# A change to a kernel

A Trainium2 kernel in raw Bass. Each change is traced through the code before it is run; then its result is given, and at the end why.

## The inputs

From the reference program:

~~~python
kernel_name = 'mk_seq_preln_d1_jaxref_r4_6215c9'
~~~

The reference program's inputs, by name, type and shape:

~~~text
L0_attn_x: float32 [8, 1024, 256]
L0_attn_in_proj_w: float32 [1024, 256]
L0_attn_conv_w: float32 [512, 512, 4]
L0_attn_conv_b: float32 [512]
L0_attn_dt_w: float32 [512, 512]
L0_attn_dt_b: float32 [512]
L0_attn_A_log: float32 [512, 16]
L0_attn_D: float32 [512]
L0_attn_B_w: float32 [16, 512]
L0_attn_C_w: float32 [16, 512]
L0_attn_out_w: float32 [256, 512]
L0_ffn_gate_w: float32 [8, 256]
L0_ffn_w_gate: float32 [8, 256, 352]
L0_ffn_w_up: float32 [8, 256, 352]
L0_ffn_w_down: float32 [8, 352, 256]
L0_ffn_sw_gate: float32 [256, 352]
L0_ffn_sw_up: float32 [256, 352]
L0_ffn_sw_down: float32 [352, 256]
L0_ffn_shared_gate_w: float32 [1, 256]
~~~

## The kernel

This version passes the check below. Parts that the changes do not touch are left out, as marked.

~~~python
from contextlib import ExitStack
import concourse.bass as bass
from concourse import mybir
F32 = mybir.dt.float32
F32R = mybir.dt.float32r
I32 = mybir.dt.int32
U32 = mybir.dt.uint32
ALU = mybir.AluOpType
ACT = mybir.ActivationFunctionType
AX = mybir.AxisListType
BATCH, SEQ, DM = 8, 1024, 256
DI, NS, TAPS = 512, 16, 4
EXPERTS, HID = 8, 352
TOK = BATCH * SEQ
P = 128
TC = 256
CHUNKS = TOK // TC
PER_SEQ = SEQ // TC
NT = TC // P
KM = DM // P
KD = DI // P
# ... lines 22 to 26 left out
TILE = TC
CAP = TOK + TILE
TILES = TOK * PICKS // TILE + EXPERTS
XG_ROWS = EXPERTS * CAP + TILE
OUT_ROWS = TOK + TILE
HALO = TAPS - 1
NEAR = 4
PIECES = NS // NEAR
THRING = 2 * HB
VRING = 8
RING = 4
# ... lines 38 to 44 stand in the diff
CLIP_EXP = 0.006737946999085467
EVACS, PROJ_USES, POST_USES = 4, 8, 6
HEAD = 1
class Chunk:
    def __init__(self, quad, pos):
        self.quad, self.pos = quad, pos
        self.par = pos % 2
        self.pair = quad * 2 + pos // 2
        self.index = quad * 4 + pos
    def plus(self, n):
        k = self.pos + n
        return Chunk(self.quad + k // 4, k % 4)
    def fixed(self):
        return isinstance(self.index, int)
def wait(eng, sem, value):
    if not isinstance(value, int) or value > 0:
        eng.wait_ge(sem, value)
# ... lines 62 to 64 left out
def pool_products(n):
    return sum(1 for m in BY_POOL if m < n)
# ... lines 67 to 70 left out
def build(nc, x, wx, wconv, wz, wdt, wbc, wout, conv_b, dt_b, d_skip, a_log, wgate, wgu, wd, out):
# ... lines 72 to 74 left out
    b_scratch = nc.dram_tensor("b_scratch", [2, 2 * NS, TC], F32, kind="Internal").ap()
    ctx = ExitStack()
    with ctx:
        def sb(name, shape, dt=F32):
            return ctx.enter_context(nc.sbuf_tensor(name, shape, dt))
        def sem(name):
            return ctx.enter_context(nc.semaphore(name))
        w_gu = sb("w_gu", [P, KM, 2 * HID])
        w_dn = sb("w_dn", [P, HB, DM])
        w_conv = [sb(f"w_conv{i}", [P, TAPS, KM, DI], F32R) for i in range(2)]
        w_z = [sb(f"w_z{i}", [P, KM, DI], F32R) for i in range(2)]
        w_dt = sb("w_dt", [P, KD, DI])
        w_bc = sb("w_bc", [P, KD, 2 * NS])
        w_out = sb("w_out", [P, KD, DM])
        w_rt = sb("w_rt", [P, KM, FFNS])
        ident = sb("ident", [P, P])
        diag_d = sb("diag_d", [P, KD, P])
        vec = sb("vec", [P, 3, KD])
# ... lines 93 to 98 stand in the diff
        ones = sb("ones", [P, P])
        zeros = sb("zeros", [P, NT, ROW])
        step_i = sb("step_i", [P, TILES], I32)
        step_f = sb("step_f", [P, TILES])
        eps_col = sb("eps_col", [P, 1])
        neg_half = sb("neg_half", [P, NT])
        iota_i = sb("iota_i", [P, EXPERTS], I32)
        half_b = sb("half_b", [P, KD])
        two_col = sb("two_col", [P, 1])
        chunk_col = sb("chunk_col", [P, 1])
# ... lines 109 to 118 left out
        xnT = [sb(f"xnT{i}", [P, KM, HALO + TC], F32R) for i in range(2)]
        uT = [sb(f"uT{i}", [P, KD, TC]) for i in range(2)]
        b_row = sb("b_row", [2 * NS, TC])
        dtu = sb("dtu", [P, KD, TC])
        zs = [sb(f"zs{i}", [P, NT, DI]) for i in range(2)]
        y_tok = sb("y_tok", [P, NT, DI])
        b_all = [sb(f"b_all{i}", [P, NEAR, TC]) for i in range(2)]
        c_all = [sb(f"c_all{i}", [P, NEAR, TC]) for i in range(PIECES)]
        room = sb("room", [P, VRING + RING + 2, KD, TC])
        v = [room[:, i, :, :] for i in range(VRING)]
# ... lines 129 to 134 stand in the diff
        o_mv = sb("o_mv", [P, NT, 2])
        o_var = sb("o_var", [P, NT])
        o_rstd = sb("o_rstd", [P, NT])
        o_shift = sb("o_shift", [P, NT])
        xn2 = [sb(f"xn2_{i}", [P, NT, ROW]) for i in range(2)]
        xn2T = sb("xn2T", [P, KM, TC])
        lg = sb("lg", [P, NT, FFNS])
        top = sb("top", [P, NT, 8])
        top_i = sb("top_i", [P, NT, 8], U32)
        r_exp = sb("r_exp", [P, 2, NT])
# ... lines 145 to 163 left out
        assert max(2 * sum(k * n for _, k, n in parts), KD * (TAPS * DI + DM) + KM * DI) <= (VRING + RING + 2) * KD * TC
        late = room[:, :, :, :].rearrange("p r b t -> p (r b t)")
# ... lines 166 to 176 left out
        raw_z = late[:, KD * (TAPS * DI + DM):KD * (TAPS * DI + DM) + KM * DI].rearrange("p (k i) -> p k i", k=KM)
        raw_conv = late[:, 0:KD * TAPS * DI].rearrange("p (m t j) -> p m t j", m=KD, t=TAPS)
        raw_x = late[:, KD * TAPS * DI:KD * (TAPS * DI + DM)].rearrange("p (m i) -> p m i", m=KD)
        ids = [sb(f"ids{i}", [P, NT], U32) for i in range(4)]
        wts = [sb(f"wts{i}", [P, NT]) for i in range(4)]
        hid = sb("hid", [P, THRING, TC])
# ... lines 183 to 193 left out
        tap_loaded = [sem(f"tap_loaded{t}") for t in range(TAPS)]
# ... lines 195 to 198 left out
        comp_mm = sem("comp_mm")
        comp_done = sem("comp_done")
        low_done = sem("low_done")
# ... lines 202 to 205 left out
        c_loaded = [sem(f"c_loaded{i}") for i in range(PIECES)]
        pool_product = sem("pool_product")
        dve_product = sem("dve_product")
        dve_kept = sem("dve_kept")
# ... lines 210 to 216 left out
        evac = sem("evac")
        b_ready = sem("b_ready")
        zt_ready = sem("zt_ready")
        zs_done = sem("zs_done")
        sig_ready = sem("sig_ready")
        dt_ready = sem("dt_ready")
        dtu_ready = sem("dtu_ready")
        da_ready = sem("da_ready")
        v_mul = sem("v_mul")
        v_ready = sem("v_ready")
# ... lines 227 to 232 stand in the diff
        o_free = sem("o_free")
        post_step = sem("post_step")
        o_var_ready = sem("o_var_ready")
        o_rstd_ready = sem("o_rstd_ready")
        xn2_ready = sem("xn2_ready")
        top_ready = sem("top_ready")
        hot_ready = sem("hot_ready")
        dest_f_ready = sem("dest_f_ready")
        lg_done = sem("lg_done")
        r_den_ready = sem("r_den_ready")
# ... lines 243 to 268 left out
        RSTD_STEPS = 4
        NORM_STEPS = NT + NT - 1
        POST_STEPS = 1 + NT + (NT - 1) + (NT - 1) + NT + 2
        EARLY_LOADS, SMALL_LOADS = 7, 4
        def v_slot(n, h):
            return v_bank[(2 * n + h) % V_BANKS]
        def halves(c, n):
            return (c.index * NS + n) * 2
        def products(c, n):
            return c.index * len(BY_POOL) + pool_products(n), (c.index * dve_products(NS) + dve_products(n)) * 2
# ... lines 279 to 284 stand in the diff
                return c, (k - V_BANKS) // 2, (k - V_BANKS) % 2
            last = [m for m in range(2 * NS) if m % V_BANKS == k][-1]
            return c.plus(-1), last // 2, last % 2
        def hid_slot(c, u):
            return (u + c.par * UNITS) % THRING
        def run(body):
            body.start()
            c0 = Chunk(0, 0)
            body(c0, None, c0.plus(1), c0.plus(2))
            for n in range(1, 4):
                c = c0.plus(n)
                body(c, c.plus(-1), c.plus(1), c.plus(2))
            with body.eng.Fori(1, CHUNKS // 4 - 1) as i:
                for n in range(4):
                    c = Chunk(i, n)
                    body(c, c.plus(-1), c.plus(1), c.plus(2))
            for n in range(CHUNKS - 4, CHUNKS + 1):
                c = c0.plus(n)
                body(c if n < CHUNKS else None, c.plus(-1), c.plus(1) if n + 1 < CHUNKS else None,
                     c.plus(2) if n + 2 < CHUNKS else None)
            body.before_tiles()
            for pos in range(4):
                body.tile(Chunk(0, pos), False)
            with body.eng.Fori(1, TILES // 4 - 1) as i:
                for pos in range(4):
                    body.tile(Chunk(i, pos), False)
            for pos in range(4):
                body.tile(Chunk(TILES // 4 - 1, pos), pos == 3)
        def counted(t):
            return Chunk(t.quad + CHUNKS // 4, t.pos)
        def late_of(post):
            return None if not post or (post.fixed() and post.index == 0) else post.plus(-1)
        LAST = Chunk(0, 0).plus(CHUNKS - 1)
# ... lines 318 to 322 left out
        def _(sp):
            def sp_wait(sem_, value):
                wait(sp, sem_, value)
                sp.sem_inc(sp_settled, 1)
            def load_x(c):
                sp_wait(pr_ready, c.plus(-2).index * PROJ_USES + 1)
# ... lines 329 to 332 left out
            def write_b(c):
                sp_wait(b_ready, c.index + 1)
                sp_wait(b_loaded[0], c.plus(-1).index * 32)
                sp_wait(b_loaded[1], c.plus(-1).index * 32)
                for p in range(PIECES):
                    sp_wait(c_loaded[p], c.plus(-1).index * 16)
                sp.dma_start(b_scratch[c.par, :, :], b_row[:, :]).then_inc(b_written, 16)
            def load_b(c, p):
                sp_wait(b_written, c.index * 16 + 16)
                sp_wait(v_mul, c.index * NS + NEAR * (p - 1))
                src = b_scratch[c.par, NEAR * p:NEAR * (p + 1), :].rearrange("n t -> (n t)") \
# ... lines 344 to 346 left out
            def load_c(c, p):
                sp_wait(b_written, c.index * 16 + 16)
                by_pool, by_dve = products(c.plus(-1), NEAR * (p + 1))
                if BY_POOL:
                    sp_wait(pool_product, by_pool)
                sp_wait(dve_product, by_dve)
                src = b_scratch[c.par, NS + NEAR * p:NS + NEAR * (p + 1), :].rearrange("n t -> (n t)") \
# ... lines 354 to 358 left out
            class Body(Phases):
                eng = sp
                def start(self):
# ... lines 362 to 364 left out
                    for t in range(TAPS):
# ... lines 366 to 383 left out
                    for p in range(PIECES - 1):
                        load_c(Chunk(0, 0), p)
                def __call__(self, scan, post, proj, norm):
                    if norm:
                        load_x(norm)
                    if scan:
                        load_c(scan, PIECES - 1)
                        load_b(scan, 2)
                        load_b(scan, 3)
                    if late_of(post):
                        store(late_of(post))
                    if scan:
                        load_res(scan)
                    if proj:
                        write_b(proj)
                        load_b(proj, 0)
                        load_b(proj, 1)
                        for p in range(PIECES - 1):
                            load_c(proj, p)
# ... lines 403 to 417 left out
                def tile(self, t, last):
# ... lines 419 to 422 left out
                    if not last:
                        self.load_tokens(t.plus(1))
# ... lines 425 to 433 left out
        def _(pe):
# ... lines 435 to 439 left out
            def proj_norm(c):
                pe.wait_ge(xn_ready, c.index * NT + NT)
                wait(pe, zs_done, c.index * NT - 1)
                transposes(pr_bank[0], [x_in[c.par][:, k, b * P:(b + 1) * P] for b in range(KM) for k in range(NT)]) \
                    .then_inc(pr_ready, 1)
            def proj_conv(c, half, j):
                pe.wait_ge(evac, c.index * EVACS + 1)
                wait(pe, zs_done, c.index * NT)
                if half == 0 and j == 0:
                    wait(pe, h_ready, units_out(c.plus(-3), 1))
                if half == 1 and j == 0:
                    wait(pe, mix_done, c.index - 2 + HEAD)
                col = (2 * half + j) * P
                for x_part, w_part in PASSES:
                    if x_part:
                        pe.wait_ge(xn_low, c.index + 1)
                    for n, (t, b) in enumerate((t, b) for t in range(TAPS) for b in range(KM)):
                        last = mm(pr_bank[1 - half][:, j * TC:(j + 1) * TC], w_conv[w_part][:, t, b, col:col + P],
                                  xnT[x_part][:, b, t:t + TC], start=(n == 0 and (x_part, w_part) == PASSES[0]),
                                  stop=(n == TAPS * KM - 1 and (x_part, w_part) == PASSES[-1]))
                if j == 1:
                    last.then_inc(pr_ready, 1)
            def proj_dt(c, half):
                pe.wait_ge(evac, c.index * EVACS + 3 + half)
                for j in range(2):
                    col = (2 * half + j) * P
                    for b in range(KD):
                        last = mm(pr_bank[half][:, j * TC:(j + 1) * TC], w_dt[:, b, col:col + P],
                                  uT[c.par][:, b, :], start=(b == 0), stop=(b == KD - 1))
                last.then_inc(pr_ready, 1)
            def proj_bc(c):
                pe.wait_ge(evac, c.index * EVACS + 3)
                for b in range(KD):
                    last = mm(pr_bank[1][0:2 * NS, 0:TC], w_bc[:, b, :], uT[c.par][:, b, :], start=(b == 0),
                              stop=(b == KD - 1))
                last.then_inc(pr_ready, 1)
            def proj_z(c, k):
                pe.wait_ge(dt_ready, c.index * NT + k + 1)
                if c.fixed() and c.index == 0:
                    pe.wait_ge(comp_done, TAPS * KM + 1)
                    pe.wait_ge(low_done, TAPS * KM + 1)
# ... lines 481 to 484 left out
            def skip(c):
                wait(pe, y_ready, c.index * NT)
                for k in range(NT):
                    for b in range(KD):
                        mm(tr_bank[k][:, b * P:(b + 1) * P], uT[c.par][:, b, k * P:(k + 1) * P], diag_d[:, b, :],
                           start=(b == 0), stop=False, skip_group_check=True)
            def state_transpose(c, n):
                by_pool, by_dve = products(c, n + 1)
                if n in BY_POOL:
                    pe.wait_ge(pool_product, by_pool)
                else:
                    pe.wait_ge(dve_product, by_dve)
                for k in range(NT):
                    for b in range(KD):
                        last = mm(tr_bank[k][:, b * P:(b + 1) * P], v[n % VRING][:, b, k * P:(k + 1) * P], ident[:, :],
                                  is_transpose=True, start=False, stop=(n == NS - 1), skip_group_check=True)
                last.then_inc(tr_ready, 1)
            def post_y(c, h):
                pe.wait_ge(y_ready, c.index * NT + NT)
                wait(pe, o_free, c.index * POST_USES + h + HEAD)
                if h == 0:
                    pe.wait_ge(h_ready, units_out(c.plus(-1), 2))
                transposes(o_bank, [y_tok[:, k, b * P:(b + 1) * P]
                                    for b in (2 * h, 2 * h + 1) for k in range(NT)]).then_inc(o_ready, 1)
            def post_out(c):
                pe.wait_ge(o_free, c.index * POST_USES + 2 + HEAD)
                for k in range(NT):
                    for b in range(KD):
                        last = mm(o_bank[:, k * DM:(k + 1) * DM], yT[:, b, k * P:(k + 1) * P], w_out[:, b, :],
                                  start=(b == 0), stop=(b == KD - 1))
# ... lines 515 to 539 left out
            def gate_up(c, u, w, xT, tiled):
# ... lines 541 to 550 left out
                for g in range(2):
                    col = g * HID + u * P
                    for b in range(KM):
                        last = mm(bank[0:rows, g * TC:(g + 1) * TC], w[:, b, col:col + rows], xT[:, b, :],
# ... lines 555 to 587 left out
            class Body(Phases):
                eng = pe
                def start(self):
                    pe.sem_inc(dn_ready, 1 + HEAD)
                    pe.wait_ge(x_part_loaded, 16)
                    for t in range(TAPS):
                        pe.wait_ge(tap_loaded[t], 16)
                        for b in range(KM):
                            n = t * KM + b
                            if n == TAPS * KM - 1:
                                pe.wait_ge(pool_const, 11)
                                pe.wait_ge(comp_done, 2 + 1)
                                pe.wait_ge(low_done, 2 + 1)
                                proj_norm(Chunk(0, 0))
                            for m in range(KD):
                                last = mm(banks[n][:, :], raw_x[:, m, b * P:(b + 1) * P],
                                          raw_conv[:, m, t, :], start=(m == 0), stop=(m == KD - 1))
                            last.then_inc(comp_mm, 1)
                    pe.wait_ge(comp_done, TAPS * KM)
                    pe.wait_ge(low_done, TAPS * KM)
                    pe.wait_ge(dve_const, 1)
                    pe.wait_ge(w_early, 16 * EARLY_LOADS)
                    for slot in range(NS):
                        project(Chunk(0, 0), slot)
                    proj_norm(Chunk(0, 1))
                def __call__(self, scan, post, proj, norm):
                    for slot in range(NS):
                        if slot == 0 and post:
                            state_transpose(post, NS - 2)
                            state_transpose(post, NS - 1)
# ... lines 618 to 621 left out
                        if slot == 2 and scan:
                            skip(scan)
                        if slot > 0 and slot % 2 == 0 and scan:
                            state_transpose(scan, slot - 2)
                            state_transpose(scan, slot - 1)
# ... lines 627 to 634 left out
                        if proj:
                            project(proj, slot)
# ... lines 637 to 644 left out
                def tile(self, t, last):
# ... lines 646 to 649 left out
                    if not last:
                        tile_transpose(t.plus(1))
                    gate_up(c, 1, t_gu[t.par], xtT[t.par], True)
                    if not (t.fixed() and t.index == 0):
                        self.tile_down(t.plus(-1))
                    gate_up(c, 2, t_gu[t.par], xtT[t.par], True)
                    if last:
                        self.tile_down(t)
                def tile_down(self, t):
                    pe.wait_ge(dn_loaded[t.par], t.pair * 16 + 16)
                    down(counted(t), t_dn[t.par], True)
            run(Body())
        @block.scalar
        def _(act):
            af = nc.scalar.activation
            def decays(c, n):
                if n == 0:
# ... lines 667 to 676 stand in the diff
                elif not (c.fixed() and c.index == 0 and c_ is not c):
                    if c_.pos != 3:
                        act.wait_ge(dve_kept, kept(c_, n_)[1] + h_ + 1)
                    else:
# ... lines 681 to 686 stand in the diff
            def normed(dst, src, scale, shift, ready):
                for k in range(NT):
                    af(dst[:, k, 0:DM], src[:, k, :], ACT.Identity, scale=scale[:, k:k + 1],
                       bias=shift[:, k:k + 1]).then_inc(ready, 1)
            def norm_apply(c):
                act.wait_ge(p_rstd_ready, (c.index + 1) * RSTD_STEPS)
                normed(x_in[c.par], x_in[c.par], p_rstd, p_shift, xn_ready)
            def take_normed(c):
                act.wait_ge(pr_ready, c.index * PROJ_USES + 1)
                wait(act, xn_low, c.index)
                for part in xnT:
                    tail = part[:, :, TC:TC + HALO] if c.pos else halo_zero[:, :, :]
                    af(part[:, :, 0:HALO], tail, ACT.Copy).then_inc(halo_done, 1)
                act.wait_ge(halo_done, c.index * 2 + 2)
                af(xnT[0][:, :, HALO:HALO + TC], pr_bank[0][:, :].rearrange("p (b t) -> p b t", b=KM), ACT.Copy) \
                    .then_inc(evac, 1)
            def project(c, slot):
                done = c.index * PROJ_USES
                if slot in (2, 5):
                    h = slot // 3
                    act.wait_ge(pr_ready, done + 2 + h)
                    for j in range(2):
                        b = 2 * h + j
                        last = af(uT[c.par][:, b, :], pr_bank[1 - h][:, j * TC:(j + 1) * TC], ACT.Identity,
                                  bias=vec[:, 0, b:b + 1])
                    last.then_inc(evac, 1)
                if slot in (7, 8):
                    h = slot - 7
                    act.wait_ge(pr_ready, done + 5 + h)
                    for j in range(2):
                        b = 2 * h + j
                        block_ = pr_bank[h][:, j * TC:(j + 1) * TC]
                        last = af(block_, block_, ACT.Tanh, scale=0.5, bias=half_b[:, b:b + 1])
                    last.then_inc(sig_ready, 1)
                if slot == 6:
                    act.wait_ge(pr_ready, done + 4)
                    wait(act, b_written, c.index * 16)
                    af(b_row[:, :], pr_bank[1][0:2 * NS, 0:TC], ACT.Copy).then_inc(evac, 1)
                    act.wait_ge(evac, (c.index + 1) * EVACS)
                    act.sem_inc(b_ready, 1)
                if slot in (10, 11):
                    k = slot - 10
                    act.wait_ge(pr_ready, done + 7 + k)
                    wait(act, y_ready, c.index * NT - NT)
                    af(zs[c.par][:, k, :], pr_bank[k][:, :], ACT.Tanh, scale=0.5).then_inc(zt_ready, 1)
            def finish(c, slot):
                if slot in (1, 2):
                    h = slot - 1
                    act.wait_ge(o_ready, c.index * POST_USES + h + 1)
                    af(yT[:, 2 * h:2 * h + 2, :], o_bank[:, :].rearrange("p (b t) -> p b t", b=2), ACT.Copy) \
# ... lines 737 to 741 left out
                if slot == 7:
                    act.wait_ge(o_ready, c.index * POST_USES + 4)
                    af(xn2T[:, :, :], o_bank[:, :].rearrange("p (b t) -> p b t", b=KM), ACT.Copy).then_inc(o_free, 1)
                if slot == 10:
                    act.wait_ge(top_ready, c.index + 1)
                    wait(act, second_done, c.index)
                    for k in range(NT):
                        af(r_exp[:, 0, k:k + 1], top[:, k, 0:1], ACT.Exp, scale=-1.0, bias=top[:, k, 1:2])
                    af(r_exp[:, 1, :], lg[:, :, EXPERTS], ACT.Exp, scale=-1.0).then_inc(r_exp_ready, 1)
                    act.wait_ge(r_exp_ready, c.index + 1)
                    af(r_den[:, :, :], r_exp[:, :, :], ACT.Identity, scale=2.0, bias=two_col[:, 0:1]) \
                        .then_inc(r_den_ready, 1)
                if slot == 11:
                    wait(act, token_done, c.index)
                    af(xn2[c.par][:, :, ID_COL].bitcast(U32), token_f[:, :], ACT.Copy).then_inc(id_ready, 1)
                    act.wait_ge(id_ready, c.index + 1)
                    af(token_f[:, :], token_f[:, :], ACT.Identity, bias=chunk_col[:, 0:1]).then_inc(token_done, 1)
                if slot == 12:
                    act.wait_ge(dest_f_ready, c.index + 1)
                    af(dest[c.par][:, :], dest_f[:, :], ACT.Copy).then_inc(dest_ready, 1)
            def gate(c, u, tiled):
# ... lines 763 to 766 left out
                af(hid[0:rows, hid_slot(c, u), :], bank[0:rows, 0:TC], ACT.Tanh, scale=0.5).then_inc(th_ready, 1)
            class Body(Phases):
                eng = act
                def start(self):
                    act.wait_ge(w_small, 16 * SMALL_LOADS)
                    af(a_exp[:, :, :], a_raw[:, :, :], ACT.Exp).then_inc(a_exp_done, 1)
                    for n in range(TAPS * KM):
                        if n == TAPS:
                            norm_apply(Chunk(0, 0))
                        if n < TAPS * KM - 1:
                            act.wait_ge(comp_mm, n + 1)
                        if n == TAPS * KM - 1:
                            act.wait_ge(pool_const, 11)
                            take_normed(Chunk(0, 0))
                            act.wait_ge(comp_mm, n + 1)
                        af(w_conv[0][:, n // KM, n % KM, :], banks[n][:, :], ACT.Copy).then_inc(comp_done, 1)
                    act.wait_ge(w_early, 16 * EARLY_LOADS)
                    af(w_z[0][:, :, :], raw_z, ACT.Copy).then_inc(comp_done, 1)
                    act.wait_ge(dve_const, 3)
                    norm_apply(Chunk(0, 1))
                    for slot in range(NS):
# ... lines 788 to 796 left out
                def __call__(self, scan, post, proj, norm):
                    def ahead(n):
                        return (None, 0) if not scan else (scan, n) if n < NS else (proj, n - NS)
                    for slot in range(NS):
                        c, n = ahead(slot + DECAY_LEAD)
                        if c:
                            decays(c, n)
                        c, n = ahead(slot + 1)
                        if c:
                            add_eps(c, n, 1)
                        if post:
                            finish(post, slot)
                        if proj:
# ... lines 810 to 815 stand in the diff
                        if norm and slot == 14:
                            take_normed(norm)
                        if scan and slot in BY_POOL and scan.pos != 3:
                            keep_last(scan, slot)
                        c, n = ahead(slot + 2)
                        if c:
                            add_eps(c, n, 0)
                def before_tiles(self):
                    self.turned(Chunk(0, 0))
                def turned(self, t):
                    act.wait_ge(o_ready, CHUNKS * POST_USES + t.index + 1)
                    af(xtT[t.par], o_bank[:, :].rearrange("p (b t) -> p b t", b=KM), ACT.Copy).then_inc(o_free, 1)
                def tile(self, t, last):
                    c = counted(t)
                    gate(c, 0, True)
                    if not last:
                        self.turned(t.plus(1))
                    gate(c, 1, True)
                    if not (t.fixed() and t.index == 0):
                        self.tile_out(t.plus(-1))
# ... lines 836 to 838 left out
                def tile_out(self, t):
# ... lines 840 to 843 left out
                    for k in range(NT):
                        last = af(yt[t.par][:, k, :], dn_bank(True)[:, k * DM:(k + 1) * DM], ACT.Copy,
                                  scale=wts[t.pos][:, k:k + 1])
# ... lines 847 to 851 left out
        def _(pool):
            def dt_times_u(c):
# ... lines 854 to 856 left out
                pool.wait_ge(dt_ready, c.index * 2 + 2)
                wait(pool, v_mul, c.index * NS)
                nc.gpsimd.tensor_tensor(out=dtu[:, :, :], in0=dt[c.par][:, :, :], in1=uT[c.par][:, :, :],
                                        op=ALU.mult).then_inc(dtu_ready, 1)
                pool.wait_ge(dtu_ready, c.index + 1)
            def c_times_state(c, n):
                pool.wait_ge(half_ready, halves(c, n + 1))
                if c.pos != 3:
                    pool.wait_ge(carry_done, kept(c, n + 1)[0])
                pool.wait_ge(c_loaded[n // NEAR], c.index * 16 + 16)
                row = c_all[n // NEAR][:, n % NEAR:n % NEAR + 1, :].to_broadcast([P, KD, TC])
                s = v[n % VRING][:, :, :]
                nc.gpsimd.tensor_tensor(out=s, in0=s, in1=row, op=ALU.mult).then_inc(pool_product, 1)
            def b_times_dtu(c, n):
                piece = n // NEAR
                if n == 0:
                    dt_times_u(c)
                if n % NEAR == 0:
                    pool.wait_ge(b_loaded[piece % 2], (c.index * 2 + piece // 2 + 1) * 16)
                wait(pool, tr_ready, c.index * NS + n - VRING + 1)
                row = b_all[piece % 2][:, n % NEAR:n % NEAR + 1, :].to_broadcast([P, KD, TC])
                nc.gpsimd.tensor_tensor(out=v[n % VRING][:, :, :], in0=dtu[:, :, :], in1=row, op=ALU.mult) \
                    .then_inc(v_mul, 1)
            def rstd(out, var, mv, shift, ready, done, c):
                pool.wait_ge(ready, c.index + 1)
                nc.gpsimd.tensor_tensor(out=var[:, :], in0=mv[:, :, 1], in1=ln_eps[:, :], op=ALU.add) \
# ... lines 883 to 887 left out
                nc.gpsimd.tensor_tensor(out=shift[:, :], in0=mv[:, :, 0], in1=out[:, :], op=ALU.mult) \
                    .then_inc(done, 1)
                pool.wait_ge(done, c.index * RSTD_STEPS + 3)
                nc.gpsimd.tensor_tensor(out=shift[:, :], in0=shift[:, :], in1=minus_one[:, :], op=ALU.mult) \
                    .then_inc(done, 1)
            def second_weight(c):
                pool.wait_ge(scat_done[c.par], c.pair * PICKS * NT * 16 + 16 + NT * 16)
                w = xn2[c.par][:, :, W_COL]
                nc.gpsimd.tensor_tensor(out=w, in0=w, in1=r_exp[:, 0, :], op=ALU.mult).then_inc(second_done, 1)
# ... lines 897 to 908 left out
            class Body(Phases):
                eng = pool
                def start(self):
# ... lines 912 to 932 left out
                    nc.gpsimd.memset(two_col[:, :], 2.0)
                    nc.gpsimd.memset(chunk_col[:, :], float(TC))
                    nc.gpsimd.memset(minus_one[:, :], -1.0)
                    nc.gpsimd.memset(ln_eps[:, :], LN_EPS)
                    nc.gpsimd.memset(neg_half[:, :], -0.5).then_inc(pool_const, 1)
                    pool.wait_ge(pool_const, 11)
                    for i in range(2):
                        pool.dma_start(xg[EXPERTS * CAP + i * P:EXPERTS * CAP + (i + 1) * P, :], zeros[:, i, :]) \
                            .then_inc(scat_done[i], 16)
                        pool.dma_start(out[TOK + i * P:TOK + (i + 1) * P, :], zeros[:, 0, 0:DM]) \
# ... lines 943 to 948 stand in the diff
                    for n in range(MUL_LEAD):
                        b_times_dtu(Chunk(0, 0), n)
                def __call__(self, scan, post, proj, norm):
                    for slot in range(NS):
                        if scan and slot - 1 in BY_POOL:
                            c_times_state(scan, slot - 1)
                        if post and slot == 5:
                            rstd(o_rstd, o_var, o_mv, o_shift, o_var_ready, o_rstd_ready, post)
                        if norm and slot == 3:
                            rstd(p_rstd, p_var, p_mv, p_shift, p_var_ready, p_rstd_ready, norm)
# ... lines 959 to 964 left out
                        if scan and n < NS:
                            b_times_dtu(scan, n)
                        if scan and proj and n >= NS:
                            b_times_dtu(proj, n - NS)
# ... lines 969 to 972 left out
                def tile(self, t, last):
                    if not (t.fixed() and t.index == 0):
                        self.send(t.plus(-1))
                    if last:
                        self.send(t)
                def send(self, t):
                    pool.wait_ge(yt_ready, t.index + 1)
                    pool.wait_ge(ids_ready, t.index + 1)
                    if not (t.fixed() and t.index == 0):
                        last = t.plus(-1)
                        pool.wait_ge(sent[last.par], (last.pair + 1) * NT * 16)
                    pool.sem_inc(pool_settled, 1)
                    for k in range(NT):
                        nc.gpsimd.indirect_dma_start(
                            out=out[:, :], out_offset=bass.IndirectOffsetOnAxis(
                                ap=ids[t.pos][:, k:k + 1], axis=0),
                            in_=yt[t.par][:, k, :], in_offset=None, compute_op=ALU.add).then_inc(sent[t.par], 16)
            run(Body())
        @block.vector
        def _(dve):
# ... lines 993 to 1003 left out
            def stats(c, src, st, mv, step, ready, done):
                wait(dve, done, c.index * RSTD_STEPS)
# ... lines 1006 to 1012 left out
            def norm_stats(c):
                dve.wait_ge(x_loaded[c.par], c.pair * 16 + 16)
                wait(dve, xn_ready, c.index * NT)
                stats(c, x_in[c.par], p_st, p_mv, Steps(norm_step, NORM_STEPS, c), p_var_ready, p_rstd_ready)
            def low_normed(c):
                dve.wait_ge(evac, c.index * EVACS + 1)
                vec_e.tensor_tensor(out=xnT[1][:, :, HALO:HALO + TC],
                                    in0=pr_bank[0][:, :].rearrange("p (b t) -> p b t", b=KM),
                                    in1=xnT[0][:, :, HALO:HALO + TC], op=ALU.subtract).then_inc(xn_low, 1)
            def proj_dt(c, h):
                dve.wait_ge(sig_ready, c.index * 2 + h + 1)
                vec_e.tensor_scalar(out=dt[c.par][:, 2 * h:2 * h + 2, :],
                                    in0=pr_bank[h][:, :].rearrange("p (j t) -> p j t", j=2),
                                    scalar1=1.0, scalar2=2.0 * DT_MIN, op0=ALU.add, op1=ALU.max) \
                    .then_inc(dt_ready, 1)
            def proj_gate(c, k):
                dve.wait_ge(zt_ready, c.index * NT + k + 1)
                g = zs[c.par][:, k, :]
                vec_e.scalar_tensor_tensor(out=g, in0=g, scalar=1.0, in1=pr_bank[k][:, :], op0=ALU.add,
                                           op1=ALU.mult).then_inc(zs_done, 1)
# ... lines 1033 to 1056 stand in the diff
                for h in range(2):
                    dve.wait_ge(half_ready, halves(c, n) + h + 1)
                    vec_e.tensor_tensor(out=v[n % VRING][:, 2 * h:2 * h + 2, :],
                                        in0=v_slot(n, h)[:, :].rearrange("p (j t) -> p j t", j=2), in1=row,
# ... lines 1061 to 1066 stand in the diff
                dve.wait_ge(zs_done, (c.index + 1) * NT)
                for k in range(NT):
                    vec_e.scalar_tensor_tensor(out=y_tok[:, k, :], in0=tr_bank[k][:, :], scalar=0.5,
                                               in1=zs[c.par][:, k, :], op0=ALU.mult, op1=ALU.mult) \
                        .then_inc(y_ready, 1)
            def finish(c, slot, step):
                if slot == 0:
                    post_gate(c)
                if slot == 4:
                    dve.wait_ge(o_ready, c.index * POST_USES + 3)
                    dve.wait_ge(res_loaded, c.index * 16 + 16)
                    r = x1[c.par][:, :, :].rearrange("p k d -> p (k d)")
                    step.did(vec_e.tensor_tensor(out=r, in0=o_bank[:, :], in1=r, op=ALU.add))
# ... lines 1080 to 1082 left out
                if slot == 9:
# ... lines 1084 to 1097 left out
                    vec_e.tensor_tensor(
                        out=hot[:, :, :, :],
                        in0=o_bank[:, NT * FFNS:NT * FFNS + EXPERTS].unsqueeze(1).unsqueeze(1).to_broadcast(full),
                        in1=top_i[:, :, 0:PICKS].rearrange("p k n -> p n k").unsqueeze(3).to_broadcast(full),
# ... lines 1102 to 1104 left out
                if slot == 11:
# ... lines 1106 to 1109 left out
                    for n in range(PICKS):
                        last = vec_e.tensor_tensor(
                            out=picked[:, n, :, :],
                            in0=o_bank[:, 0:NT * EXPERTS].rearrange("p (k e) -> p k e", k=NT), in1=hot[:, n, :, :],
                            op=ALU.mult)
# ... lines 1115 to 1117 left out
                    vec_e.tensor_reduce(dest_f[:, :], picked[:, :, :, :].rearrange("p n k e -> p (n k) e"), AX.X,
                                        ALU.add).then_inc(dest_f_ready, 1)
                    assert step.k == POST_STEPS, step.k
            def gated(c, u, tiled):
# ... lines 1122 to 1124 left out
                vec_e.scalar_tensor_tensor(out=h, in0=h, scalar=1.0, in1=gu_bank(c, u, tiled)[0:rows, 0:TC],
                                           op0=ALU.add, op1=ALU.mult).then_inc(hg_ready, 1)
                dve.wait_ge(hg_ready, c.index * UNITS + u + 1)
                vec_e.tensor_tensor(out=h, in0=h, in1=gu_bank(c, u, tiled)[0:rows, TC:2 * TC], op=ALU.mult) \
                    .then_inc(h_ready, 1)
            def mix(c):
                dve.wait_ge(dn_ready, c.index + 2 + HEAD)
                for k in range(NT):
                    r = x1[c.par][:, k, :]
                    last = vec_e.scalar_tensor_tensor(out=r, in0=dn_bank(False)[:, k * DM:(k + 1) * DM],
                                                      scalar=w_sh[c.par][:, k:k + 1], in1=r, op0=ALU.mult,
                                                      op1=ALU.add)
                last.then_inc(mix_done, 1)
            def tile_table():
# ... lines 1139 to 1147 left out
                did(vec_e.tensor_tensor(
                    out=n_gt[:, :, :], in0=n_tok[:, :].unsqueeze(2).to_broadcast([P, EXPERTS, TOK // TILE]),
                    in1=t_row[:, 0:TOK // TILE].unsqueeze(1).to_broadcast([P, EXPERTS, TOK // TILE]), op=ALU.is_gt))
                did(vec_e.tensor_reduce(n_tiles[:, :], n_gt[:, :, :], AX.X, ALU.add))
                did(vec_e.tensor_tensor_scan(n_incl[:, :], ones[:, 0:EXPERTS], n_tiles[:, :], 0.0, ALU.mult, ALU.add))
                did(vec_e.tensor_tensor(out=past[:, :, :], in0=n_incl[:, :].unsqueeze(1).to_broadcast(full),
                                        in1=step_f[:, :].unsqueeze(2).to_broadcast(full), op=ALU.is_le))
                did(vec_e.tensor_reduce(t_exp[:, :], past[:, :, :], AX.X, ALU.add))
                did(vec_e.tensor_tensor(out=past_t[:, :, :], in0=past[:, :, :],
                                        in1=n_tiles[:, :].unsqueeze(1).to_broadcast(full), op=ALU.mult))
                did(vec_e.tensor_reduce(t_used[:, :], past_t[:, :, :], AX.X, ALU.add))
# ... lines 1159 to 1161 left out
                did(vec_e.tensor_tensor(out=t_row[:, :], in0=t_row[:, :], in1=t_used[:, :], op=ALU.add))
# ... lines 1163 to 1165 left out
            class Body(Phases):
                eng = dve
                def start(self):
# ... lines 1169 to 1172 left out
                    dve.wait_ge(pool_const, 11)
                    for b in range(KD):
                        last = vec_e.tensor_scalar(out=diag_d[:, b, :], in0=ident[:, :], scalar1=vec[:, 2, b:b + 1],
                                                   scalar2=None, op0=ALU.mult)
                    last.then_inc(dve_const, 1)
                    vec_e.tensor_copy(step_f[:, :], step_i[:, :])
                    vec_e.tensor_copy(token_f[:, :], token_i[:, :])
                    vec_e.tensor_copy(iota_f[:, :], iota_i[:, :]).then_inc(dve_const, 1)
                    dve.wait_ge(dve_const, 2)
                    vec_e.tensor_scalar_mul(first_row[:, :], iota_f[:, :], float(CAP))
# ... lines 1183 to 1188 stand in the diff
                    norm_stats(Chunk(0, 0))
                    for n in range(TAPS * KM):
                        if n == TAPS * KM - 1:
                            low_normed(Chunk(0, 0))
                            dve.wait_ge(w_early, 16 * EARLY_LOADS)
                            vec_e.tensor_scalar_mul(w_bc[:, :, 0:NS], w_bc[:, :, 0:NS], 0.5)
                        dve.wait_ge(comp_done, n + 1)
                        vec_e.tensor_tensor(out=w_conv[1][:, n // KM, n % KM, :], in0=banks[n][:, :],
                                            in1=w_conv[0][:, n // KM, n % KM, :], op=ALU.subtract) \
                            .then_inc(low_done, 1)
                    dve.wait_ge(comp_done, TAPS * KM + 1)
                    vec_e.tensor_tensor(out=w_z[1][:, :, :], in0=raw_z, in1=w_z[0][:, :, :], op=ALU.subtract) \
                        .then_inc(low_done, 1)
                    norm_stats(Chunk(0, 1))
                    dve.wait_ge(a_max_done, 1)
                    vec_e.tensor_scalar(out=a_flag[:, :], in0=a_max[:, 1:2], scalar1=CLIP, scalar2=None,
                                        op0=ALU.is_gt).then_inc(dve_const, 1)
                    dve.wait_ge(dve_const, 5)
                    self.flag = dve.value_load(a_flag[0:1, 0:1], min_val=0, max_val=1)
                    dve.wait_ge(evac, 3)
                    for h in range(2):
                        proj_dt(Chunk(0, 0), h)
                        dve.wait_ge(dt_ready, h + 1)
                        last = vec_e.tensor_tensor(out=dtu[:, 2 * h:2 * h + 2, :], in0=dt[0][:, 2 * h:2 * h + 2, :],
                                                   in1=uT[0][:, 2 * h:2 * h + 2, :], op=ALU.mult)
# ... lines 1214 to 1219 stand in the diff
                    for slot in range(NS):
                        if scan:
                            scans(scan, slot, self.flag)
                        if scan and slot not in BY_POOL:
                            c_times_state(scan, slot)
                        if post:
# ... lines 1226 to 1231 stand in the diff
                        if norm and slot == 15:
                            low_normed(norm)
                        if norm and slot == 2:
                            norm_stats(norm)
                        if post:
                            for u in units_of(slot, GATE_SLOT):
                                gated(post, u, False)
                            if slot == MIX_SLOT and late_of(post):
                                mix(late_of(post))
                def before_tiles(self):
                    mix(LAST)
                    tile_table()
                def tile(self, t, last):
# ... lines 1245 to 1247 left out
                    if not (t.fixed() and t.quad == 0):
                        dve.wait_ge(sent[t.par], (t.pair - 1) * NT * 16)
                    vec_e.tensor_copy(ids[t.pos][:, :], xt[t.par][:, :, ID_COL].bitcast(U32))
                    vec_e.tensor_copy(wts[t.pos][:, :], xt[t.par][:, :, W_COL]).then_inc(ids_ready, 1)
# ... lines 1252 to 1254 left out
def kernel(**inputs):
# ... lines 1256 to 1270 left out
    arrays = {
        "x": cont(g["L0_attn_x"].reshape(TOK, DM)),
        "wx": rows(in_w[0:DI]),
        "wconv": cont(g["L0_attn_conv_w"].transpose(1, 2, 0).reshape(KD, P, TAPS, DI).transpose(1, 0, 2, 3)),
# ... lines 1275 to 1293 left out
~~~

## The check

Each version is built for the chip and then run in the instruction-level simulator with its race detector on. The run must end, and the outputs must be finite and agree with the reference within bounds. A version can fail by a data race, a semaphore race, a deadlock, NaN or inf, wrong values, a read of memory that it has not written, or a refusal by the build. The simulator fills memory that was never written with NaN and refuses most reads of bytes that still belong to an earlier tile.

## Change 1, to the kernel above

~~~diff
--- before.py
+++ after.py
@@ -38,7 +38,7 @@
 V_BANKS = 3
 MUL_LEAD, DECAY_LEAD = 5, 3
 PASSES = [(0, 0), (0, 1), (1, 0)]
-BY_POOL = [0, 2, 4, 6, 8, 10, 12]
+BY_POOL = [0, 2, 4, 6, 8, 10]
 ROW = DM + 4
 ID_COL, W_COL = DM, DM + 1
 LN_EPS, STATE_EPS, DT_MIN, CLIP = 1e-5, 1e-6, 1e-4, 5.0
@@ -93,6 +93,7 @@
         a_raw = sb("a_raw", [P, KD, NS])
         a_exp = sb("a_exp", [P, KD, NS])
         neg_a = sb("neg_a", [P, KD, NS])
+        neg_a_by_state = sb("neg_a_by_state", [P, NS, KD])
         a_max = sb("a_max", [P, 2])
         a_flag = sb("a_flag", [P, 1], I32)
         upper = sb("upper", [P, P])
@@ -129,6 +130,8 @@
         da = [room[:, VRING + i, :, :] for i in range(RING)]
         dt = [room[:, VRING + RING + i, :, :] for i in range(2)]
         carry = sb("carry", [P, NS, KD])
+        first_da = sb("first_da", [P, NS, KD])
+        lead_in = sb("lead_in", [P, NS, KD])
         yT = sb("yT", [P, KD, TC])
         x1 = [sb(f"x1_{i}", [P, NT, DM]) for i in range(2)]
         o_st = sb("o_st", [P, NT, 6])
@@ -227,6 +230,11 @@
         clip_done = sem("clip_done")
         half_ready = sem("half_ready")
         carry_done = sem("carry_done")
+        da_zeroed = sem("da_zeroed")
+        first_arg = sem("first_arg")
+        first_da_ready = sem("first_da_ready")
+        lead_ready = sem("lead_ready")
+        lead_added = sem("lead_added")
         tr_ready = sem("tr_ready")
         y_ready = sem("y_ready")
         o_ready = sem("o_ready")
@@ -279,6 +287,8 @@
         def kept(c, n):
             before_c = c.quad * 3 + min(c.pos, 3)
             return before_c * len(BY_POOL) + pool_products(n), (before_c * dve_products(NS) + dve_products(n)) * 2
+        def carried(c):
+            return c.quad * 3 + c.pos - 1
         def before(c, n, h):
             k = 2 * n + h
             if k >= V_BANKS:
@@ -667,10 +677,12 @@
                     act.wait_ge(dt_ready, c.index * NT + NT)
                 wait(act, half_ready, halves(c, n - RING + 1))
                 for b in range(KD):
-                    last = af(da[n % RING][:, b, :], dt[c.par][:, b, :], ACT.Exp, scale=neg_a[:, b, n:n + 1])
+                    last = af(da[n % RING][:, b, 1:TC], dt[c.par][:, b, 1:TC], ACT.Exp, scale=neg_a[:, b, n:n + 1])
                 last.then_inc(da_ready, 1)
             def add_eps(c, n, h):
                 act.wait_ge(v_mul, c.index * NS + n + 1)
+                if c.pos:
+                    act.wait_ge(lead_added, carried(c) * (NS // 2) + n // 2 + 1)
                 c_, n_, h_ = before(c, n, h)
                 if n_ in BY_POOL:
                     wait(act, half_ready, halves(c_, n_) + h_ + 1)
@@ -681,6 +693,9 @@
                         act.wait_ge(dve_product, products(c_, n_)[1] + h_ + 1)
                 af(v_slot(n, h)[:, :], v[n % VRING][:, 2 * h:2 * h + 2, :].rearrange("p b t -> p (b t)"), ACT.Identity,
                    bias=eps_col[:, 0:1]).then_inc(v_ready, 1)
+            def first_decays(c):
+                act.wait_ge(first_arg, carried(c) + 1)
+                af(first_da[:, :, :], first_da[:, :, :], ACT.Exp).then_inc(first_da_ready, 1)
             def keep_last(c, n):
                 act.wait_ge(half_ready, halves(c, n + 1))
                 af(carry[:, n, :], v[n % VRING][:, :, TC - 1], ACT.Copy).then_inc(carry_done, 1)
@@ -810,6 +825,8 @@
                             project(proj, slot)
                         if norm and slot == 4:
                             norm_apply(norm)
+                        if proj and proj.pos and slot == 10:
+                            first_decays(proj)
                         if post:
                             for u in units_of(slot, GATE_SLOT):
                                 gate(post, u, False)
@@ -943,6 +960,10 @@
                             .then_inc(dump_zero, 16)
                     for n in range(2):
                         rstd(p_rstd, p_var, p_mv, p_shift, p_var_ready, p_rstd_ready, Chunk(0, n))
+                    pool.wait_ge(comp_done, TAPS * KM + 1)
+                    pool.wait_ge(low_done, TAPS * KM + 1)
+                    pool.wait_ge(comp_mm, TAPS * KM)
+                    nc.gpsimd.memset(room[:, VRING:VRING + RING, :, 0:1], 0.0).then_inc(da_zeroed, 1)
                     pool.wait_ge(dve_const, 4)
                     nc.gpsimd.partition_all_reduce(a_max[:, 1:2], a_max[:, 0:1], P, bass.bass_isa.ReduceOp.max) \
                         .then_inc(a_max_done, 1)
@@ -1033,24 +1054,37 @@
             def scans(c, n, flag):
                 with dve.If(flag > 0):
                     dve.wait_ge(da_ready, c.index * NS + n + 1)
-                    vec_e.tensor_scalar_max(da[n % RING][:, :, :], da[n % RING][:, :, :], CLIP_EXP).then_inc(clip_done, 1)
+                    vec_e.tensor_scalar_max(da[n % RING][:, :, 1:TC], da[n % RING][:, :, 1:TC], CLIP_EXP).then_inc(clip_done, 1)
                     dve.wait_ge(clip_done, c.index * NS + n + 1)
                     settle()
                 dve.wait_ge(da_ready, c.index * NS + n + 1)
-                by_pool, by_dve = kept(c.plus(-1), n + 1)
-                if c.pos and n in BY_POOL:
-                    dve.wait_ge(carry_done, by_pool)
-                if c.pos and n not in BY_POOL:
-                    dve.wait_ge(dve_kept, by_dve)
                 for h in range(2):
                     dve.wait_ge(v_ready, halves(c, n) + h + 1)
-                    for j in range(2):
-                        b = 2 * h + j
-                        init = carry[:, n, b:b + 1] if c.pos else 0.0
-                        p = v_slot(n, h)[:, j * TC:(j + 1) * TC]
-                        s = v[n % VRING][:, b, :] if n in BY_POOL else p
-                        last = vec_e.tensor_tensor_scan(s, da[n % RING][:, b, :], p, init, ALU.mult, ALU.add)
-                    last.then_inc(half_ready, 1)
+                    decay = da[n % RING][:, 2 * h:2 * h + 2, :].rearrange("p b t -> p (b t)")
+                    p = v_slot(n, h)[:, :]
+                    s = v[n % VRING][:, 2 * h:2 * h + 2, :].rearrange("p b t -> p (b t)") if n in BY_POOL else p
+                    vec_e.tensor_tensor_scan(s, decay, p, 0.0, ALU.mult, ALU.add).then_inc(half_ready, 1)
+            def first_args(c):
+                dve.wait_ge(dt_ready, c.index * NT + NT)
+                wait(dve, lead_ready, carried(c) * PIECES)
+                vec_e.tensor_tensor(out=first_da[:, :, :], in0=neg_a_by_state[:, :, :],
+                                    in1=dt[c.par][:, :, 0].unsqueeze(1).to_broadcast([P, NS, KD]), op=ALU.mult) \
+                    .then_inc(first_arg, 1)
+            def add_lead(c, n):
+                if n % NEAR == 0:
+                    by_pool, by_dve = kept(c.plus(-1), n + NEAR)
+                    dve.wait_ge(carry_done, by_pool)
+                    dve.wait_ge(dve_kept, by_dve)
+                    dve.wait_ge(first_da_ready, carried(c) + 1)
+                    wait(dve, lead_added, carried(c) * (NS // 2))
+                    vec_e.scalar_tensor_tensor(out=lead_in[:, n:n + NEAR, :], in0=first_da[:, n:n + NEAR, :],
+                                               scalar=CLIP_EXP, in1=carry[:, n:n + NEAR, :], op0=ALU.max,
+                                               op1=ALU.mult).then_inc(lead_ready, 1)
+                    dve.wait_ge(lead_ready, carried(c) * PIECES + n // NEAR + 1)
+                dve.wait_ge(v_mul, c.index * NS + n + 2)
+                firsts = room[:, n % VRING:n % VRING + 2, :, 0]
+                vec_e.tensor_tensor(out=firsts, in0=firsts, in1=lead_in[:, n:n + 2, :], op=ALU.add) \
+                    .then_inc(lead_added, 1)
             def c_times_state(c, n):
                 dve.wait_ge(c_loaded[n // NEAR], c.index * 16 + 16)
                 row = c_all[n // NEAR][:, n % NEAR:n % NEAR + 1, :].to_broadcast([P, 2, TC])
@@ -1061,6 +1095,8 @@
                                         op=ALU.mult).then_inc(dve_product, 1)
                     last = v_slot(n, h)[:, :].rearrange("p (j t) -> p j t", j=2)[:, :, TC - 1]
                     if c.pos != 3:
+                        if c.pos:
+                            dve.wait_ge(lead_ready, carried(c) * PIECES + n // NEAR + 1)
                         vec_e.tensor_copy(carry[:, n, 2 * h:2 * h + 2], last).then_inc(dve_kept, 1)
             def post_gate(c):
                 dve.wait_ge(tr_ready, (c.index + 1) * NS)
@@ -1183,6 +1219,7 @@
                     vec_e.tensor_scalar_mul(base[:, :], iota_f[:, :], float(CAP))
                     dve.wait_ge(a_exp_done, 1)
                     vec_e.tensor_scalar_mul(half_b[:, :], vec[:, 1, :], 0.5)
+                    vec_e.tensor_scalar_mul(neg_a_by_state[:, :, :], a_exp[:, :, :].rearrange("p b n -> p n b"), -0.5)
                     vec_e.tensor_scalar_mul(neg_a[:, :, :], a_exp[:, :, :], -0.5).then_inc(dve_const, 1)
                     vec_e.reduce_max(a_max[:, 0:1], a_exp[:, :, :].rearrange("p b n -> p (b n)"), AX.X) \
                         .then_inc(dve_const, 1)
@@ -1214,6 +1251,7 @@
                     last.then_inc(dtu_ready, 1)
                     proj_gate(Chunk(0, 0), 0)
                     proj_gate(Chunk(0, 0), 1)
+                    dve.wait_ge(da_zeroed, 1)
                     low_normed(Chunk(0, 1))
                 def __call__(self, scan, post, proj, norm):
                     step = Steps(post_step, POST_STEPS, post) if post else None
@@ -1226,6 +1264,12 @@
                             finish(post, slot, step)
                         if proj and slot in (8, 9):
                             proj_dt(proj, slot - 8)
+                        if scan and slot % 2:
+                            c, n = (scan, slot + 3) if slot + 3 < NS else (proj, slot + 3 - NS)
+                            if c and c.pos:
+                                add_lead(c, n)
+                        if proj and proj.pos and slot == 9:
+                            first_args(proj)
                         if proj and slot == 11:
                             proj_gate(proj, 0)
                             proj_gate(proj, 1)
~~~

### Trace

1. The diff in order.
 - `BY_POOL` loses 12, so state 12 becomes a DVE product.
 - New SBUF: `neg_a_by_state`, `first_da`, `lead_in`, each [P, 16, 4] or the same count. New semaphores: `da_zeroed`, `first_arg`, `first_da_ready`, `lead_ready`, `lead_added`. New `carried(c)`.
 - ACT: `decays` writes only columns 1:TC of `da`, `add_eps` waits for `lead_added`, and `first_decays` is new at slot 10.
 - Pool: three waits and a memset of column 0 of `room[8:12]`.
 - DVE: the clip covers 1:TC, one scan replaces two per half, `first_args` and `add_lead` are new, and `c_times_state` gains a `lead_ready` wait.
 - DVE start: writes `neg_a_by_state` and waits for `da_zeroed`.

2. Arithmetic of the joined scan. The old first state was da0*carry + v0 + eps. Now `da` column 0 is zero, and v0 receives max(exp(..), CLIP_EXP)*carry before `add_eps` adds eps. At element 256 of the 512-wide scan the decay is block 1's column 0, also zero, so block 0's state does not leak in. With `c.pos` 0 no lead is added and the old init was 0.0, so the result agrees. The clip is unconditional on the lead: dt is tanh+1, at most 2, `neg_a` is -0.5*a, and the flag is off only for a <= 5, where the exponent stays at or above -5. Both cases agree.

3. Does column 0 stay zero? Exp and clip write 1:TC only. The memset covers room indices 8 to 11, which are exactly `da`. `room` also holds raw weights at start. The pool waits `comp_done` 9 and `low_done` 9 (ACT and DVE have finished `raw_z`) and `comp_mm` 8 (PE has finished `raw_conv` and `raw_x`). DVE waits `da_zeroed` 1 before any scan. The initial loads precede those reads.

4. Can that startup block hang? Pool first runs `rstd` for chunk 1, which needs `norm_stats(Chunk(0, 1))`. DVE issues that after the ninth `low_done`, so the new waits add nothing circular. `dve_const` keeps its count, because `neg_a_by_state` carries no increment. It sits ahead of `neg_a` on DVE, whose increment is covered by `dve.wait_ge(dve_const, 5)`. Its source is behind `a_exp_done`.

5. First use: scan = chunk 0, proj = chunk 1, `carried` = 0. At DVE slots 8 and 9 `proj_dt` runs, then `first_args` waits `dt_ready` 4 and writes `first_da`. ACT slot 10 waits `first_arg` 1. DVE slot 9 needs `v_ready` for state 9, whose second half is issued at ACT slot 8, and `sig_ready` from slots 7 and 8. No cycle forms. At slot 13 `add_lead(chunk 1, 0)` waits kept(chunk 0, 4): `carry_done` 2 (states 0, 2) and `dve_kept` 4 (states 1, 3 by two halves). The counts match the writes of carry 0..3. `first_da_ready` 1 follows ACT slot 10.

6. Does pool supply v early enough? `wait_ge(v_mul, c.index*NS + n + 2)` wants state n+1. With MUL_LEAD 5 and the guards `n < NS` / `n >= NS`, state n+1 should be issued at pool slot n-4, while DVE asks at slot n-3; the line that sets n there is left out. For n = 10 that is state 11 at pool slot 6, behind `c_times_state` 4 and `rstd(post)`, which needs DVE slot 4. State 11 needs `tr_ready` through state 3, transposed at PE slot 4 from DVE slot 3 and the pool product of 2. For proj n = 0, state 1 is at pool slot 12 and needs state 9's transpose, PE slot 10. For n = 2, state 3 at pool slot 14 needs state 11's transpose, PE slot 12. Across the seam, n = 4 at slot 1 needs state 5 at pool slot 0, needing the previous state 13, PE slot 14. All are behind earlier DVE slots.

7. Does ACT wait too early? `add_eps(c, n, 0)` for even n stands at ACT slot n-2, and wants lead_added carried*8 + n//2 + 1, met by DVE slot n-3. For n = 0 it is ACT slot 14 against DVE slot 13. For odd n the same pair serves. ACT slot 12, which gives `dest_ready`, comes before anything from DVE slot 13. The left-out pool dispatch lines cannot be placed, but a dispatch on `dest_ready` at slot 12 would need DVE no further than slot 12.

8. Counts for a middle trip, c = Chunk(i, 2): `carried` = 3i+1. Earlier carried chunks gave 4 `lead_ready` and 8 `lead_added` each. At slot 9 `add_lead(scan, 12)` stands before `first_args(proj)`, so `lead_ready` carried*PIECES is reachable and guards `first_da` against overwriting. For pos 1 the three carried chunks of each earlier quad give 3i*4. With proj.pos 0 both calls are skipped. At the last chunk proj is None and `if c and c.pos` is false.

9. Write after read on `carry`. `add_lead(c, n)` reads carry n..n+3 and DVE waits its `lead_ready` before continuing. `keep_last(c, n)` waits `half_ready` of state n, raised by a scan issued after that wait. DVE's own copy has the new explicit wait. For pos 0 the previous reader was chunk pos 3 and DVE had likewise waited. The read for n = 12 waits kept(c-1, 16), all 6 pool and 20 DVE increments. That closes both directions.

10. Races on v column 0. The DVE add touches slots n%8 and n%8+1, after `v_mul`. ACT reads after `lead_added`. The next pool refill of the slot, in `b_times_dtu`, waits `tr_ready`. For pool states the scan overwrites v after `v_ready`. `lead_in` is rewritten by DVE after all of the previous chunk's `lead_added`, or later on the same queue into other rows.

11. State 12 on DVE: `products`, `kept`, `state_transpose`, `add_eps` and the `keep_last` calls all derive from `BY_POOL`. PSUM slot reuse follows `dve_kept` or `dve_product` in place of `half_ready`. ACT slot 12's first PSUM reuse after state 12 is for later states, issued in DVE order.

12. Legality. The scan has `da` in SBUF and `v_slot` in PSUM, so one PSUM input, within the Trainium skill's limit of one PSUM tensor input for VectorE (PSUM page). 512 fp32 is one bank. The flattened `da` and v slices are contiguous. `firsts` is [P, 2, 4] against [P, 2, 4], broadcasts are [P, 16, 4], and the pool memset is SBUF only. All starts are partition 0, so inputs share a quadrant. Growth is 768 bytes per partition; the full total cannot be formed, since allocations are left out, and the semaphore total likewise.

13. Weighing. No fault has been met. The riskiest new access is the in-place add to `firsts` between pool's product and ACT's copy; it is closed by `dve.wait_ge(v_mul, c.index * NS + n + 2)` and `act.wait_ge(lead_added, ...)`. What remains is the unseen pool dispatch and the space total. The forecast is a pass.

Verdict before the run: it passes the check (chance of passing: 83 in 100).

### Result

The version passed the check. It also gave the right result on a Trainium2 chip.

## Why change 1 passed

A near version deadlocked:

~~~text
DeadlockException: Deadlock detected!
simulate(): machine quiescent with 46 timeline(s) still parked — deadlock:
  core 0 I-12193: parked on SemWait { wait: SyncWait { sync_type: semaphore, id: 145, ant_name: Some("half_ready"), wait_mode: sem_ge_imm, wait_value: Some(54), wait_reg: None }, receive_overhead_ns: 8 }
  core 0 I-14404: parked on SemWait { wait: SyncWait { sync_type: semaphore, id: 150, ant_name: Some("lead_ready"), wait_mode: sem_ge_imm, wait_value: Some(4), wait_reg: None }, receive_overhead_ns: 7 }
[cut]
~~~

From that version to this one:

~~~diff
--- before.py
+++ after.py
@@ -1265,10 +1265,10 @@
                         if proj and slot in (8, 9):
                             proj_dt(proj, slot - 8)
-                        if proj and proj.pos and slot == 9:
-                            first_args(proj)
                         if scan and slot % 2:
                             c, n = (scan, slot + 3) if slot + 3 < NS else (proj, slot + 3 - NS)
                             if c and c.pos:
                                 add_lead(c, n)
+                        if proj and proj.pos and slot == 9:
+                            first_args(proj)
                         if proj and slot == 11:
                             proj_gate(proj, 0)
~~~

The easiest place to break is the DVE order in slot 9. `first_args(c)` may not overwrite `first_da` until the previous carried chunk's four leads have read it, so it waits `lead_ready` at `carried(c) * PIECES`. The fourth of those increments comes from `add_lead(scan, 12)`, which the same engine issues at slot 9 (9 + 3 = 12). The passing version prints that call ahead of `first_args(proj)`, so the wait can be met.

The near version swaps them. With scan chunk 1 and proj chunk 2, `carried(proj)` is 1 and the wait is for 4. Only the leads for states 0, 4 and 8 have been issued, so the count is 3, and the fourth increment stands behind the wait on one in-order queue. The message shows `lead_ready` parked at 4. `half_ready` parked at 54 is (16 + 11) * 2, state 10 of chunk 1, whose scan DVE never issues; which engine holds that wait is not printed, likely Pool's `c_times_state(scan, 10)`, since ACT would stop before its `keep_last(scan, 10)`, at `add_eps(scan, 11, 1)`, which needs `half_ready` 53.

The first carried chunk escapes in both versions, because its value is 0 and `wait` skips it. The deciding rule, that an engine cannot pass its own wait to reach the increment it needs, comes from the code's order and the message.

The trace in hindsight. Step 8 decided it: it placed `add_lead(scan, 12)` before `first_args(proj)` and tied that order to `lead_ready`. Two phrases in step 8 are false. "With proj.pos 0 both calls are skipped": scan then has pos 3, so `add_lead(scan, ...)` still runs at slots 1 to 11, the slot 9 call included. "At the last chunk proj is None and `if c and c.pos` is false": that holds only at slots 13 and 15; at slots 1 to 11 `c` is scan with pos 3 and the test is true. Step 6 rested on the left-out line that sets Pool's `n`, and step 12 on left-out allocations for the banks and space; the pass settles that the build fits and that this order does not hang.

To carry over. When a change adds a wait that protects a buffer from being overwritten, and the increments it counts come from the same engine, check that the last counted increment is issued before the wait, starting with the first trip where the wait value is not 0.
